# A change to a kernel

A Trainium2 kernel in Tile for eight cores. Each change is traced through the code before it is run; then its result is given, and at the end why.

## The inputs

From the reference program:

~~~python
kernel_name = 'mk_adaln_d1_jaxref_r8_d39bb7'
~~~

The reference program's inputs, by name, type and shape, before any split over the cores:

~~~text
L0_attn_x: bfloat16 [4, 1024, 128]
L0_attn_w_qkv: bfloat16 [384, 128]
L0_attn_w_proj: bfloat16 [128, 128]
L0_attn_b_proj: bfloat16 [128]
L0_ffn_g1: bfloat16 [128]
L0_ffn_g2: bfloat16 [128]
L0_ffn_wq: bfloat16 [128, 1024]
L0_ffn_wk: bfloat16 [128, 256]
L0_ffn_wv: bfloat16 [128, 256]
L0_ffn_wo: bfloat16 [1024, 128]
L0_ffn_router_w: bfloat16 [128, 8]
L0_ffn_router_b: bfloat16 [8]
L0_ffn_w1: bfloat16 [8, 128, 256]
L0_ffn_w2: bfloat16 [8, 128, 256]
L0_ffn_w3: bfloat16 [8, 256, 128]
L0_c: bfloat16 [4, 128]
L0_wmod: bfloat16 [128, 768]
~~~

## The kernel

This version passes the check below. Parts that the changes do not touch are left out, as marked.

~~~python
import numpy as np
import concourse.bass as bass
from concourse import mybir
from concourse.libnrt import (
    PhysicalAddress,
    get_dma_mask_from_physical,
    logical_to_physical_core_id,
)
DT = mybir.dt
F32, F32R, F16, BF16, U32 = DT.float32, DT.float32r, DT.float16, DT.bfloat16, DT.uint32
ACT = mybir.ActivationFunctionType
ALU = mybir.AluOpType
AX = mybir.AxisListType
ET = mybir.EngineType
CHIP = [list(range(8))]
SHIFT = 15.0
GROUPS = [[0], [1, 7], [2, 6], [3, 5], [4]]
def input_shard_spec():
    return {
        "L0_attn_x": (("core_a", "core_b"), None, None),
        "L0_c": (("core_a", "core_b"), None),
    }
def _tables():
# ... lines 24 to 37 left out
    for p in range(2):
        q = 8 * a + 4 * p + jj
        for slot in range(2):
            pp = p if slot == 0 else 1 - p
            k = 8 * a + 4 * pp + jj
            hid = np.where(k[None, :] <= q[:, None], 0.0, -60000.0)
            for half in range(2):
                mask[p, 64 * half : 64 * half + 64, 64 * slot : 64 * slot + 64] = hid
    import ml_dtypes
    lower = np.triu(np.ones((128, 128), np.float32), 1)
# ... lines 48 to 63 left out
    t32[:, 128:144] = np.tile(np.arange(8), 2)[None]
# ... lines 65 to 68 left out
def kernel(tc, ins, outs):
# ... lines 70 to 75 left out
    with ExitStack() as es:
        sb = es.enter_context(tc.tile_pool(name="sb", bufs=1))
        ps = es.enter_context(tc.tile_pool(name="ps", bufs=1, space=bass.MemoryType.PSUM))
        wk_pool = es.enter_context(tc.tile_pool(name="wk", bufs=2))
        def S(shape, dt, name, **kw):
            return sb.tile(shape, dt, name=name, **{"tag": name, **kw})
        def W(shape, dt, tag, bufs=2):
            return wk_pool.tile(shape, dt, name=tag, tag=tag, bufs=bufs)
        turn = [0]
        def P1(name, tag=None):
            if tag is None:
                turn[0] += 1
                tag = "op"[turn[0] % 2]
            return ps.tile([128, 512], F32, name=name, tag=tag, bufs=2)
        def P2(name):
            return ps.tile([128, 2, 512], F32, name=name, tag="S", bufs=2)
        V, G, A, T = nc.vector, nc.gpsimd, nc.scalar, nc.tensor
        mm = T.matmul
        PE_, AC_, DV_, PO_ = ET.PE, ET.Activation, ET.DVE, ET.Pool
# ... lines 95 to 128 left out
        dma(out=rope[:], in_=rope_d[:, :, :, :][bass.ds(par, 1)].rearrange("o q s u -> q (o s) u"))
        t16 = S([128, 1216], F16, "t16")
        dma(out=t16[:], in_=t16_d[:, :, :][bass.ds(pid, 1)].rearrange("o q u -> q (o u)"))
        maskt = t16[:, 0:128]
# ... lines 133 to 149 left out
        iota0 = t32[:, 128:144]
        iota1 = t32[:, 144:160]
        identb = S([128, 128], BF16, "identb")
        ones16 = S([128, 128], F16, "ones16")
        onesb = S([128, 128], BF16, "onesb")
        mhalf = S([128, 8], F32, "mhalf")
        warm = S([128, 1], F32, "warm")
        warmp = S([128, 1], F32, "warmp")
        onep = S([128, 1], F32, "onep")
        V.memset(onep[:], 1.0)
        shiftb = S([128, 1], F32, "shiftb")
        id2 = S([128, 64], F16, "id2")
        wqs = S([128, 1024], BF16, "wqs")
        wks = S([128, 256], BF16, "wks")
        G.memset(mhalf[:], -0.5)
        G.tensor_tensor(warmp[:], onep[:], mhalf[:, 0:1], op=ALU.pow)
        G.memset(onesb[:], 1.0)
        G.memset(wo[0:127, :, 128:129], 0.0)
        idle = S([128, 512], BF16, "idle")
        V.memset(idle[:], 0.0)
        def keep_warm(n, tag=None):
            p = P2("pidle")[:, 0, :] if tag == "S" else P1("pidle", tag)[:]
            for _ in range(n):
                mm(p, lhsT=idle[:, 0:128], rhs=idle[:], start=True, stop=True)
# ... lines 174 to 177 left out
        ce = S([128, 1], F32, "ce")
        half = {}
        def x_tile(eng, t):
            return xb16[t // 2 % 2][:, bass.ds((half[eng] if t < 4 else 2 - half[eng]) + t % 2, 1), :].rearrange("q o e -> q (o e)")
        def row(r):
            return r.rearrange("q (o e) -> q o e", o=1).to_broadcast([128, 4, 128])
# ... lines 184 to 188 left out
        def bn(t):
            V.bn_stats(st1[:, t, :], x_tile(V, t))
        def aggr(a):
            for t in range(a, a + 2):
                V.bn_aggr(mv1[:, t, :], st1[:, t, :])
        def ln_rstd(a):
            V.tensor_scalar(mv1[:, a : a + 2, 1], mv1[:, a : a + 2, 1], 1e-5, None, ALU.add)
            G.tensor_tensor(rs1[:, a : a + 2], mv1[:, a : a + 2, 1], mhalf[:, 0:2], op=ALU.pow)
        def ln_shift(a):
            V.scalar_tensor_tensor(nb1[:, a : a + 2], mv1[:, a : a + 2, 0], -1.0, rs1[:, a : a + 2], ALU.mult, ALU.mult)
        def ln_apply(t, act):
            if act:
                A.activation(xn[:, t, :], x_tile(A, t), ACT.Identity, bias=nb1[:, t : t + 1], scale=rs1[:, t : t + 1])
            else:
                V.tensor_scalar(xn[:, t, :], x_tile(V, t), mv1[:, t, 0:1], rs1[:, t : t + 1], ALU.subtract, ALU.mult)
# ... lines 204 to 206 left out
        D1 = S([128, 1], F32, "D1")
        sa16 = S([128, 1], F16, "sa16")
        Ah = S([128, 128], F16, "Ah")
        Al = S([128, 128], F16, "Al")
        sc1 = float(1.0 / np.sqrt(np.float32(8.0)))
        wT = S([128, 2, 128], BF16, "wT")
        avec = S([128, 2], F32, "avec")
        xTh = S([128, 1024], F16, "xTh")
        xTl = S([128, 1024], F16, "xTl")
        Qh = S([128, 512], F16, "Qh")
        Ql = S([128, 512], F16, "Ql")
        slb = S([128, 2, 128], BF16, "slb")
        own = slice(0, 512)
        def pxt_mm(pt, t):
            T.transpose(pt[:, 128 * (t % 4) : 128 * (t % 4) + 128], xn[:, t, :], identf)
        def xt_hi(pt, hf):
            A.activation(xTh[:, 512 * hf : 512 * hf + 512], pt[:], ACT.Copy, scale=D1[:])
        def xt_lo(pt, hf):
            cs = slice(512 * hf, 512 * hf + 512)
            V.scalar_tensor_tensor(xTl[:, cs], pt[:], D1[:], xTh[:, cs], ALU.mult, ALU.subtract)
        bound = S([128, 64], F32, "bound")
        rwf = S([128, 8], F32, "rwf")
# ... lines 229 to 232 left out
        def front():
            half[V] = V.partition_id() % 2 * 2
            A.activation(ce[:], cT[:], ACT.Exp, scale=-1.0)
            half[A] = A.partition_id() % 2 * 2
            bn(0)
            bn(1)
# ... lines 239 to 242 left out
            V.reciprocal(ce[:], ce[:])
            A.activation(cf[:], cT[:], ACT.Copy, scale=ce[:])
            A.activation(sl[:, 0:1], cT[:], ACT.Copy, scale=ce[:])
            A.activation(sl[:, 1:2], sl[:, 0:1], ACT.Identity, scale=-1.0, bias=cf[:])
            keep_warm(3, "p")
            pA = P1("pA", "o")
# ... lines 249 to 264 left out
            ln_apply(1, True)
            A.activation(Ah[:], pA[:, 0:128], ACT.Copy, scale=sc1)
            ln_apply(2, True)
            aggr(6)
# ... lines 269 to 304 left out
            xt_lo(pt1, 1)
            A.activation(Qh[:], pq, ACT.Identity, bias=avec[:, 0:1])
            pT = ps.tile([128, 2, 128], BF16, name="pT", tag="p", bufs=2)
            T.transpose(pT[:, 0, :], wqkv[:, 2, :], identb[:])
            T.transpose(pT[:, 1, :], wp[:], identb[:])
            V.scalar_tensor_tensor(Ql[:], pq, avec[:, 0:1], Qh[:], ALU.add, ALU.subtract)
            A.copy(wT[:], pT[:])
            G.tensor_scalar(gcol[:], gc16[:], float(np.sqrt(128.0)), None, ALU.mult)
            for hf in range(2):
                r = slice(64 * hf, 64 * hf + 64)
# ... lines 315 to 326 left out
        rb = S([128, 128], F32, "rb")
        wpg = S([128, 2, 128], F16, "wpg")
        wpgf = S([128, 128], F32, "wpgf")
        xbase = S([128, 4, 128], F32, "xbase")
        def modulate_mm():
            pmb = P1("pmb", "o")
            for k in range(2):
                mm(pmb[:], lhsT=slb[:, k, :], rhs=wmod[:, 256:768], start=(k == 0), stop=(k == 1))
            A.copy(mods[:], pmb[:].rearrange("q (i e) -> q i e", i=4))
        def modulate1():
            V.tensor_scalar(gt[:], gview, 0.0, 2.0, ALU.is_ge, ALU.mult)
            V.scalar_tensor_tensor(ab[:], gview, -1.0, gview, ALU.mult, ALU.max)
        def modulate2():
            V.tensor_scalar(gview, ab[:], 0.25, None, ALU.max)
            V.scalar_tensor_tensor(gview, gt[:], 1.0, gview, ALU.subtract, ALU.mult)
            G.tensor_tensor(wpgf[:], wpT, ga, op=ALU.mult)
            G.tensor_copy(wpg[:, 0, :], wpgf[:])
            G.tensor_tensor(wpg[:, 1, :], wpgf[:], wpg[:, 0, :], op=ALU.subtract)
# ... lines 345 to 357 left out
        g2gb = S([128, 128], F32, "g2gb")
        w3g = S([128, 8, 2, 128], F16, "w3g")
        V1 = S([128, 8, 256], F32R, "V1")
        x1 = S([128, 4, 128], F32, "x1")
        eps_root = float(np.sqrt(128e-6))
        hhx = S([128, 4, 129], F32, "hhx")
        G.memset(hhx[:, :, 128:129], eps_root)
        hh = hhx[:, :, 0:128]
        tn = S([128, 4, 128], F32, "tn")
        tT = S([128, 2, 512], F16, "tT")
        tP = S([128, 2, 512], F16, "tP")
        mx = S([128, 4], F32, "mx")
        rsum = S([128, 4], F32, "rsum")
# ... lines 371 to 374 left out
        def values1(hf):
            pvv = P1("pvv", "o")
            for t in range(4):
                kb = 4 * hf + t
                for i, xt in enumerate((xTh, xTl)):
                    mm(pvv[:, 128 * t : 128 * t + 128], lhsT=xt[:, 128 * kb : 128 * kb + 128], rhs=wvT, start=(i == 0), stop=(i == 1))
            pvr = pvv[:].rearrange("q (t d) -> q t d", t=4)
            vs = V1[:, 4 * hf : 4 * hf + 4, :]
            A.copy(vs[:, :, 0:128], pvr)
            return pvr, vs
        def values2(pvr, vs):
            V.tensor_tensor(vs[:, :, 128:256], pvr, vs[:, :, 0:128].bitcast(F32), op=ALU.subtract)
        def scores1(j):
            qs = slice(128 * j, 128 * j + 128)
            sp = P2("s1")
            for hf in range(2):
                cs = slice(512 * hf, 512 * hf + 512)
                mm(sp[:, hf, :], lhsT=Qh[:, qs], rhs=xTh[:, cs], start=True, stop=False)
                mm(sp[:, hf, :], lhsT=Qh[:, qs], rhs=xTl[:, cs], start=False, stop=False)
            for hf in range(2):
                cs = slice(512 * hf, 512 * hf + 512)
                mm(sp[:, hf, :], lhsT=Ql[:, qs], rhs=xTh[:, cs], start=False, stop=True)
            V.tensor_reduce(mx[:, j : j + 1], sp[:], axis=AX.XY, op=ALU.max, negate=True)
            pe = W([128, 1024], F32, "big", bufs=4)
            return sp, pe
        def exp1(j, sp, pe):
            A.activation(pe[:], sp[:].rearrange("q a b -> q (a b)"), ACT.Exp, bias=mx[:, j : j + 1], accum_out=rsum[:, j : j + 1])
            return pe
        def flip1(j, pe):
            PT = W([128, 8, 128], F32R, "big", bufs=4)
# ... lines 405 to 417 left out
        def weigh1(j, PT):
            po = P1("po1", "o")
            for kb in range(8):
                mm(po[:, 0:256], lhsT=PT[:, kb, :], rhs=V1[:, kb, :], start=(kb == 0), stop=(kb == 7))
            return po
        def scale1(j, po):
            r = rsum[:, j : j + 1]
            on = W([128, 128], F32, "on1")
            onh = W([128, 2, 128], F16, "onh1")
            A.activation(onh[:, 0, :], po[:, 0:128], ACT.Copy, scale=r)
            V.scalar_tensor_tensor(on[:], po[:, 0:128], r, onh[:, 0, :], ALU.mult, ALU.subtract)
            return onh, on
        def scale2(j, po, onh, on):
            V.scalar_tensor_tensor(onh[:, 1, :], po[:, 128:256], rsum[:, j : j + 1], on[:], ALU.mult, ALU.add)
        def residual1(j, onh):
            p = P1("p2", "op"[j % 2])
            for i, (l, r) in enumerate(((0, 0), (0, 1), (1, 0))):
                mm(p[:, 0:128], lhsT=onh[:, l, :], rhs=wpg[:, r, :], start=(i == 0), stop=(i == 2))
            V.tensor_tensor(x1[:, j, :], p[:, 0:128], xbase[:, j, :], op=ALU.add)
        def rstd2(j):
            V.tensor_scalar(rs2[:, j : j + 1], mv2[:, j, 1:2], 1e-5, None, ALU.add)
            G.tensor_tensor(rs2[:, j : j + 1], rs2[:, j : j + 1], mhalf[:, 0:1], op=ALU.pow)
        def norm2(j):
            V.scalar_tensor_tensor(hh[:, j, :], hh[:, j, :], rs2[:, j : j + 1], sbr, ALU.mult, ALU.add)
        def square2(j):
            jk = W([128, 129], F32, "junk")
            A.activation(jk[:], hhx[:, j, :], ACT.Square, accum_out=ss2[:, j : j + 1])
            G.tensor_tensor(ss2[:, j : j + 1], ss2[:, j : j + 1], mhalf[:, 0:1], op=ALU.pow)
        def turned(i, j):
            return tT[:, i, :].rearrange("c (d j) -> c j d", j=4)[:, j, :]
        def turn2(j):
            p = P1("ptt", "op"[j % 2])
            T.transpose(p[:, 0:128], tn[:, j, :], identf)
            A.activation(turned(0, j), p[:, 0:128], ACT.Copy, scale=g1c)
            return p
        with tc.manual_schedule(engines={PE_, AC_, DV_, PO_}):
# ... lines 454 to 483 left out
        G.tensor_tensor(g2gb[:], rows16[:, 1, :], gb, op=ALU.mult)
        G.tensor_scalar(g2gb[:], g2gb[:], float(np.sqrt(128.0)), None, ALU.mult)
        gathered = [S([128, 8, 256], BF16, f"gathered{half}", tag=("xn", "gathered")[half]) for half in range(2)]
        with tc.collective(replica_groups=CHIP, shared_outs=[tP[:]], sems=1, alternate_barrier_sems=True) as cc:
            for arm in tc.SwitchCoreId([ET.Pool], n=128):
# ... lines 489 to 492 left out
        def rotary(p1, p2, slot, eng=None):
            c, s = rope[:, 2 * slot, :], rope[:, 2 * slot + 1, :]
            m1 = W([128, 512], F32, "m1", bufs=5)
            m2 = W([128, 512], F32, "m2")
            V.tensor_tensor(m1[:], p1[:], c, op=ALU.mult)
            V.tensor_tensor(m2[:], p2[:], s, op=ALU.mult)
            (eng or G).tensor_tensor(m1[:], m1[:], m2[:], op=ALU.add)
            return m1[:].rearrange("c (k u) -> c k u", u=64)
        def raw_begin(w, blk, t, tag):
            p = proj(w, blk, t, tag)
            raw = W([128, 512], F32, "raw")
            swp = W([128, 512], F32, "swp")
            A.copy(raw[:], p[:])
            for h in range(2):
                for k in range(2):
                    a, b = 64 * h + 32 * k, 64 * h + 32 * (1 - k)
                    dma(out=swp[a : a + 32, :], in_=raw[b : b + 32, :])
            return raw, swp
        def raw_cos(rs, slot, eng):
            m1 = W([128, 512], F32, "m1", bufs=5)
            eng.tensor_tensor(m1[:], rs[0][:], rope[:, 2 * slot, :], op=ALU.mult)
            return m1, rs[1]
        def raw_sin(rs, slot):
            V.tensor_tensor(rs[1][:], rs[1][:], rope[:, 2 * slot + 1, :], op=ALU.mult)
            G.tensor_tensor(rs[0][:], rs[0][:], rs[1][:], op=ALU.add)
            return rs[0][:].rearrange("c (k u) -> c k u", u=64)
        def split(mv, hi, lo, eng=None):
            A.copy(hi, mv)
            (eng or G).tensor_tensor(lo, mv, hi, op=ALU.subtract)
        def proj(w, blk, t, tag, p=None):
            p = P1("pj", tag) if p is None else p
            for i in range(2):
                mm(p[:], lhsT=w[:, 128 * blk : 128 * blk + 128], rhs=t[:, i, :], start=(i == 0), stop=(i == 1))
            return p
        kh = S([128, 2, 8, 2, 64], F16, "kh")
        kl = S([128, 2, 8, 2, 64], F16, "kl")
        tB = S([128, 2, 8, 128], F16, "tB")
        def gather_t(slot, t, eng):
            for i in range(2):
                eng(tB[:, i, :, 64 * slot : 64 * slot + 64], t[:, i, :].rearrange("c (k u) -> c k u", u=64))
        def k_rot(m, slot, tag, eng):
            t = (tT, tP)[slot]
            return rotary(proj(wk, m, t, tag), proj(wks, m, t, tag), slot, eng)
        def k_split(mv, m, slot, eng=None):
            split(mv, kh[:, m, :, slot, :], kl[:, m, :, slot, :], eng)
        def attend_all(safe):
            qh = S([128, 8, 512], F16, "qh", tag="b2")
            ql = S([128, 8, 512], F16, "ql", tag="b3")
            va = S([128, 8, 4, 128], F32R, "va", tag="b1")
            V.memset(va[:, :, :, 127:128].bitcast(F32), 1.0)
            def q_rot(blk, tag, eng):
                return rotary(proj(wq, blk, tT, tag), proj(wqs, blk, tT, tag), 0, eng)
            def q_split(mv, blk):
                split(mv, *(t[:, blk, :].rearrange("c (k u) -> c k u", u=64) for t in (qh, ql)))
            def values_mm(kp, tag):
                p = P1("pvp", tag)
                for kk in range(2):
                    kb = 2 * kp + kk
                    for i in range(2):
                        mm(p[:, 256 * kk : 256 * kk + 256], lhsT=tB[:, i, kb, :], rhs=wv[:], start=(i == 0), stop=(i == 1))
                return p
            def value_views(kp, p):
                return p[:].rearrange("q (k h v) -> q k h v", k=2, h=4), va[:, 2 * kp : 2 * kp + 2, :, :]
            def values_hi(kp, p):
                pr, dst = value_views(kp, p)
                A.copy(dst[:, :, :, 0:64], pr)
            def values_lo(kp, p):
                pr, dst = value_views(kp, p)
                V.tensor_tensor(dst[:, :, :, 64:127], pr[:, :, :, 0:63], dst[:, :, :, 0:63].bitcast(F32), op=ALU.subtract)
            def values(kp, tag):
                p = values_mm(kp, tag)
                values_hi(kp, p)
                values_lo(kp, p)
# ... lines 566 to 571 left out
            def row_max(blk):
                m = blk % 2
                D = S([128, 512], BF16, "Dmax")
# ... lines 575 to 591 left out
            def scores(blk, gi, D):
# ... lines 593 to 607 left out
                if D is None:
                    A.activation(pe[:, :, 0:off], sp[:, :, 0:off], ACT.Exp, scale=0.125, bias=shiftb[:])
                else:
                    A.activation(pe[:, :, 0:off], sp[:, :, 0:off], ACT.Exp, scale=0.125)
                return parts, pe
            def hide(parts, pe):
                for kb, o, n in parts:
                    d = pe[:, :, o : o + 64]
                    V.tensor_tensor(d, d.bitcast(F32), bound[:].rearrange("q (o u) -> q o u", o=1).to_broadcast([128, 2, 64]), op=ALU.min)
            def weigh(blk, gi, parts, pe, oo):
                m = blk % 2
                for kb, o, n in parts:
                    for h in range(2):
                        mm(oo[h][:, 64 * kb : 512], lhsT=va[:, kb, 2 * m + h, :], rhs=pe[:, h, o : o + n], start=(kb == 0), stop=(gi == 4), skip_group_check=True)
# ... lines 622 to 643 left out
            def project(blk, h, pair, wide=False):
                pys = []
                both = P2("pyw") if wide else None
                for jp in range(2):
                    pyv = (both[:, jp, 0:258] if wide else P1("py", "p")[:, 0:258]).rearrange("q (j e) -> q j e", j=2)
                    for jj in range(2):
                        for i, o_ in enumerate(pair):
                            mm(pyv[:, jj, :], lhsT=o_[:, 2 * jp + jj, :], rhs=wo[:, 2 * blk + h, :], start=(i == 0), stop=(i == 1))
                    pys.append(pyv)
                return pys
            def add_head(blk, h, pys, spread_=False):
# ... lines 655 to 658 left out
                for j in range(4):
                    py, ri = pys[j // 2][:, j % 2, 0:128], rinv[:, head, j : j + 1]
                    if spread_ and j >= 2:
                        t_ = W([128, 128], F32, "on1")
                        A.activation(t_[:], py, ACT.Copy, scale=ri)
                        G.tensor_tensor(acc[:, j, :], t_[:], base[:, j, :], op=ALU.add)
                    else:
# ... lines 666 to 669 left out
            with tc.manual_schedule(engines={PE_, AC_, DV_, PO_}):
# ... lines 671 to 674 left out
                    def keys(t, c):
                        return t[:].rearrange("c (k u) -> c k u", u=64)[:, c]
# ... lines 677 to 683 left out
                    def part(out_, in_, table, c):
                        V.tensor_tensor(keys(out_, c), keys(in_, c), keys(table, c), op=ALU.mult)
                    def join(a, b, c, eng):
                        eng.tensor_tensor(keys(a, c), keys(a, c), keys(b, c), op=ALU.add)
                    def k_high(a, slot, c):
                        hi, lo = kh[:, 0, c, slot, :], kl[:, 0, c, slot, :]
                        A.copy(hi, keys(a, c))
                        return lo, keys(a, c), hi
# ... lines 692 to 742 left out
                        todo[n].append((wk, 1, (tT, tP)[slot], slot, None))
                rows, work, ready = {}, [], []
                def finish(item, mv):
                    w, blk_, t, slot, dst = item
                    if dst is None:
                        k_split(mv, blk_, slot)
                    else:
                        q_split(mv, blk_)
                for i, (n, blk, gi) in enumerate(items):
                    cur = nxt
                    if i + 1 < len(items):
                        n2, b2, g2 = items[i + 1]
                        if safe and g2 == 0:
                            Ds[b2] = row_max(b2)
                        nxt = scores(b2, g2, Ds.get(b2))
                    if gi == 0:
                        oo = (P1("oA", "o"), P1("oB", "o"))
                        if n == 0:
                            values(3, "p")
                            rs1_ = raw_cos(rs1_, 0, G)
                        else:
                            work = [(it, raw_begin(*it[0:3], "p")) for it in todo.get(n, [])]
                    if n == 0 and gi == 1:
                        values(1, "p")
                        values(2, "p")
                    if n == 0 and gi == 2:
                        work = [(it, raw_begin(*it[0:3], "p")) for it in todo[0]]
                    turn_ = {(5, 3): (4, 0), (6, 0): (4, 1), (6, 3): (5, 0), (7, 0): (5, 1), (7, 3): (6, 0), (7, 4): (6, 1)}.get((n, gi))
                    if 0 < n < 5 and gi in (1, 3):
                        turn_ = (n - 1, gi // 2)
                    late = gi == 1
                    for k in range(2):
                        if turn_ is not None and late == k:
                            pys = project(order[turn_[0]], turn_[1], rows[turn_[0]][turn_[1]], n == 7 and gi == 4)
                        if k == 0:
                            weigh(blk, gi, *cur, oo)
                    if gi < 4:
                        hide(*nxt)
                    if n > 0 and gi == 0:
                        ready.extend((it, raw_sin(rs, it[3])) for it, rs in later)
                    if turn_ is not None:
                        add_head(order[turn_[0]], turn_[1], pys, n == 7 and gi == 3)
                    if n == 0 and gi == 0:
                        mv1_ = raw_sin(rs1_, 0)
                    if n == 0 and gi == 1:
                        finish(it1, mv1_)
                    if gi in (1, 2) and ready:
                        finish(*ready.pop(0))
                    if gi == 3:
                        work = [(it, raw_cos(rs, it[3], G if k == 0 else V)) for k, (it, rs) in enumerate(work)]
                    if 3 <= n <= 6 and gi == 3 and not safe:
                        for e in (2 * n - 6, 2 * n - 5):
                            G.tensor_tensor(w3g[:, e], w3[:, e], gb.rearrange("q (o e) -> q o e", o=1).to_broadcast([128, 2, 128]), op=ALU.mult)
                    if gi == 4:
                        rows[n] = done = evac(oo, n == 7, nxt, work[0:1], ready)
                        later, work = work[1:], []
                    if n == 7 and gi == 0 and not safe:
                        for g_ in gathered:
                            G.memset(g_[:], 0.0)
                keep_warm(2, "S")
                pys = []
                for h in range(2):
                    for jp in range(2):
                        py = P1("py", "po"[h])[:, 0:258].rearrange("q (j e) -> q j e", j=2)
                        for jj in range(2):
                            for i, o_ in enumerate(done[h]):
                                mm(py[:, jj, :], lhsT=o_[:, 2 * jp + jj, :], rhs=wo[:, 14 + h, :], start=(i == 0), stop=(i == 1))
                        pys.append(py)
                keep_warm(3, "S")
                for h in range(2):
                    for jp in range(2):
                        V.reciprocal(rinv[:, 14 + h, 2 * jp : 2 * jp + 2], pys[2 * h + jp][:, :, 128])
                    for j in range(4):
                        py, ri = pys[2 * h + j // 2][:, j % 2, 0:128], rinv[:, 14 + h, j : j + 1]
                        if h == 0 and j >= 2:
                            t_ = W([128, 128], F32, "on1")
                            A.activation(t_[:], py, ACT.Copy, scale=ri)
                            G.tensor_tensor(acc[:, j, :], t_[:], acc[:, j, :], op=ALU.add)
                        else:
                            V.scalar_tensor_tensor(acc[:, j, :], py, ri, acc[:, j, :], ALU.mult, ALU.add)
            return accx, rinv
        ov = out[:, :, :].rearrange("b (d k h j) e -> h k d b (j e)", k=2, h=2, j=2)
        def moe(accx, rinv):
            acc = accx[:, :, 0:128]
            four = [128, 4, 2, 8]
            def over8(a):
                return a.rearrange("q j (k o) -> q j k o", o=1).to_broadcast(four)
            def over4(a):
                return a.rearrange("q (o k x) -> q o k x", o=1, k=2).to_broadcast(four)
            def flat(a):
                return a[:].rearrange("q j k x -> q j (k x)")
            def over_channels(p, col):
                for j in range(4):
                    mm(p[:, 128 * j : 128 * j + 128], lhsT=col(j).to_broadcast([128, 128]), rhs=identb[:], start=True, stop=True)
                return p
            yT = S([128, 512], F32, "yT")
            yT16 = S([128, 512], F16, "yT16")
            msq = S([128, 4], F32, "msq")
            rstd = S([128, 4], F32, "rstd")
            lg = S([128, 4, 8], F32, "lg")
            mx8 = S([128, 4, 8], F32, "mx8")
            ix8 = S([128, 4, 8], U32, "ix8")
            oh = S(four, F32, "oh12")
            ohc = S(four, F32, "ohc")
            ohs = S(four, F32, "ohs")
            ohv = S(four, F32, "ohv")
            cnt = S([128, 32], BF16, "cnt")
            okr = S([128, 64], F32, "okr")
            oks = S([128, 1], F32, "oks")
            call = S([128, 8, 32], BF16, "call")
            sc = S([128, 4, 2], F32, "sc")
            sw = S([128, 4, 2], F32, "sw")
            base = S([128, 4, 128], F32, "base")
            ag = S([128, 4, 128], F32, "ag")
            cum = S([128, 4, 16], F32, "cum")
            val = S([128, 4, 16], F32, "val")
            best = S([128, 4, 1], F16, "best")
            rst16 = S([128, 4], F16, "rst16")
            yR = S([128, 512], F16, "yR")
            B = S([128, 512], F16, "B")
            kept = S([128, 4, 16], F32, "kept")
            wy = S([128, 4], F32, "wy")
            wx = S([128, 4], F32, "wx")
            mk = S([128, 8, 512], F16, "mk", tag="b2")
            xm = S([128, 8, 512], F16, "xm", tag="b3")
            gm = S([128, 2, 8, 512], F16, "gm", tag="b1")
            fo = [S([128, 2, 128], BF16, f"fo{half}") for half in range(2)]
            G.memset(cnt[:], 0.0)
            with tc.manual_schedule(engines={PE_, AC_, DV_, PO_}):
                jk = W([128, 129], F32, "junk")
                for t in range(4):
                    A.activation(jk[:], accx[:, t, :], ACT.Square, accum_out=msq[:, t : t + 1])
                for c in (slice(0, 2), slice(2, 4)):
                    G.tensor_tensor(rstd[:, c], msq[:, c], mhalf[:, 0:2], op=ALU.pow)
                G.tensor_tensor(base[:], acc, row(gb), op=ALU.mult)
                G.tensor_tensor(base[:], base[:], x1[:], op=ALU.add)
                r4 = rstd[:].rearrange("q (j o) -> q j o", o=1)
                pt = [P1("pyt", "po"[k]) for k in range(2)]
                for j in range(4):
                    T.transpose(pt[j // 2][:, 128 * (j % 2) : 128 * (j % 2) + 128], acc[:, j, :], identf)
                rflat = rinv[:].rearrange("q h j -> q (h j)")
                V.tensor_scalar(okr[:], rflat, 1e-35, None, ALU.is_ge)
                A.copy(yT[:, 0:256], pt[0][:, 0:256])
                V.tensor_copy(yT[:, 256:512], pt[1][:, 0:256])
                keep_warm(2, "S")
                pl = P1("pl", "o")
                for j in range(4):
                    mm(pl[:, 8 * j : 8 * j + 8], lhsT=yT[:, 128 * j : 128 * j + 128], rhs=rwg[:], start=True, stop=True)
                V.scalar_tensor_tensor(okr[:], rflat, 1e28, okr[:], ALU.is_le, ALU.mult)
                V.tensor_reduce(oks[:], okr[:], axis=AX.X, op=ALU.add)
                V.tensor_scalar(cnt[:, 16:17], oks[:], 63.5, None, ALU.is_lt)
                A.activation(yT16[:], yT[:], ACT.Copy, scale=g2c)
                A.copy(rst16[:], rstd[:])
                pR = over_channels(P2("pover")[:, 0, :], lambda j: rst16[:, j : j + 1])
                keep_warm(8, "o")
                V.tensor_tensor(lg[:], pl[:, 0:32].rearrange("q (j x) -> q j x", j=4), r4.to_broadcast([128, 4, 8]), op=ALU.mult)
                V.tensor_tensor(lg[:], lg[:], rbf[:].rearrange("q (o x) -> q o x", o=1).to_broadcast([128, 4, 8]), op=ALU.add)
                for j in range(4):
                    V.max(mx8[:, j, :], lg[:, j, :])
                for j in range(4):
                    V.max_index(ix8[:, j, :], mx8[:, j, :], lg[:, j, :])
                V.tensor_tensor(oh[:], over4(iota0), over8(ix8[:, :, 0:2]), op=ALU.is_equal)
                with nc.allow_low_precision(reason="counts of at most four are exact"):
                    V.tensor_reduce(cnt[:, 0:16], oh[:].rearrange("q j k x -> q (k x) j"), axis=AX.X, op=ALU.add)
                V.tensor_tensor(sc[:, :, 0], mx8[:, :, 1], mx8[:, :, 0], op=ALU.subtract)
                A.activation(sc[:, :, 1], sc[:, :, 0], ACT.Exp)
                A.activation(warm[:], sc[:, 0, 0:1], ACT.Gelu)
                V.tensor_copy(ohc[:, 0], oh[:, 0])
                V.tensor_tensor(ohv[:], oh[:], over4(iota1), op=ALU.mult)
                for j in range(1, 4):
                    V.tensor_tensor(ohc[:, j], ohc[:, j - 1], oh[:, j], op=ALU.add)
                V.tensor_tensor(ohc[:, :, 1, :], ohc[:, :, 1, :], ohc[:, :, 0, :], op=ALU.add)
                V.tensor_tensor(ag[:], acc, row(g2gb[:]), op=ALU.mult)
            with tc.collective(replica_groups=CHIP, shared_outs=[call[:]], sems=1) as cc:
                inc = cc.remote_dma_broadcast_einops(call[:], cnt[:], remote_sem=cc.sems[0], repeat="R p f -> S p R f")
                cc.wait_inc(cc.sems[0], inc, acquire=[call[:]])
            with tc.manual_schedule(engines={PE_, AC_, DV_, PO_}):
                pc = P1("pc", "p")
                for r in range(8):
                    cr = count[:, 128 * r : 128 * r + 128]
                    mm(pc[:, 0:16], lhsT=cr, rhs=call[:, r, 0:16], start=(r == 0), stop=False, skip_group_check=True)
                    mm(pc[:, 8:16], lhsT=cr, rhs=call[:, r, 0:8], start=False, stop=(r == 7), skip_group_check=True)
                mm(pc[:, 16:24], lhsT=onesb[:], rhs=call[:, :, 16], start=True, stop=True, skip_group_check=True)
                keep_warm(2, "o")
                V.tensor_tensor(cum[:], flat(ohc), pc[:, 0:16].rearrange("q (o x) -> q o x", o=1).to_broadcast([128, 4, 16]), op=ALU.add)
                V.scalar_tensor_tensor(val[:], cum[:], 512.0, flat(ohv), ALU.is_lt, ALU.mult)
                with nc.allow_low_precision(reason="expert numbers are exact"):
                    V.tensor_reduce(best[:], val[:], axis=AX.X, op=ALU.max)
                pB = over_channels(P1("pover", "p"), lambda j: best[:, j, :])
                keep_warm(4, "o")
                V.tensor_tensor(yR[:], yT16[:], pR[:], op=ALU.mult)
                for c in (slice(0, 256), slice(256, 512)):
                    A.copy(B[:, c], pB[:, c])
                badf = S([128, 1], F32, "badf")
                badi = S([128, 1], DT.int32, "badi")
                pab = P2("pab")
                pq = [P2("pq")[:, 0, :], P1("pq1", "o")]
                halves = [slice(0, 256), slice(256, 512)]
                def spread(e, half):
                    cs = halves[half]
                    V.tensor_scalar(mk[:, e, cs], B[:, cs], float(e + 1), None, ALU.is_equal)
                    next(steps, lambda: None)()
                    V.tensor_tensor(xm[:, e, cs], mk[:, e, cs], yR[:, cs], op=ALU.mult)
                def hidden(e):
                    for hb in range(2):
                        for k, w in enumerate((w1, w2)):
                            mm(pab[:, k, halves[hb]], lhsT=w[:, e, 128 * hb : 128 * hb + 128], rhs=xm[:, e, 0:256], start=(e == 0 and hb == 0), stop=(e == 7), skip_group_check=True)
                def hidden_quarter(e, g):
                    for k, w in enumerate((w1, w2)):
                        for hb in range(2):
                            o = 128 * (2 * k + hb)
                            mm(pq[g][:, o : o + 128], lhsT=w[:, e, 128 * hb : 128 * hb + 128], rhs=xm[:, e, 256 + 128 * g : 384 + 128 * g], start=(e == 0 and o == 0), stop=(e == 7), skip_group_check=True)
                def gelu_in(srcs, between=None):
                    a1s = [W([128, 256], F32, "a1", bufs=4) for _ in srcs]
                    gels = [W([128, 256], F16, "gel", bufs=4) for _ in srcs]
                    for t_, (a_, b_) in zip(a1s, srcs):
                        A.copy(t_[:], a_)
                    if between is not None:
                        between()
                    for t_, (a_, b_) in zip(a1s, srcs):
                        V.tensor_tensor(t_[:], t_[:], b_, op=ALU.mult)
                    for t_, g_ in zip(a1s, gels):
                        A.activation(g_[:], t_[:], ACT.Gelu)
                    return gels
                def select(hb, cs, gel, e0, n, eng):
                    g_ = gel.rearrange("q (o t) -> q o t", o=1).to_broadcast([128, n, cs.stop - cs.start])
                    eng.tensor_tensor(gm[:, hb, e0 : e0 + n, cs], mk[:, e0 : e0 + n, cs], g_, op=ALU.mult)
                outputs = [0] * 4
                def output(js, hb, e0, n):
                    for j in js:
                        for e in range(e0, e0 + n):
                            outputs[j] += 1
                            mm(py[j][:, 0:128], lhsT=gm[:, hb, e, 128 * j : 128 * j + 128], rhs=w3g[:, e, hb, :], start=(outputs[j] == 1), stop=(outputs[j] == 16))
                def finish(half):
                    for jj in range(2):
                        j = 2 * half + jj
                        V.scalar_tensor_tensor(fo[half][:, jj, :], py[j][:, 0:128], wy[:, j : j + 1], base[:, j, :], ALU.mult, ALU.add)
                steps = iter((
                    lambda: V.tensor_scalar(sw[:, :, 0], sc[:, :, 1], 1.0, None, ALU.add),
                    lambda: V.reciprocal(sw[:, :, 0], sw[:, :, 0]),
                    lambda: V.tensor_tensor(sw[:, :, 1], sc[:, :, 1], sw[:, :, 0], op=ALU.mult),
                    lambda: V.tensor_tensor(ohs[:], oh[:], over8(sw[:]), op=ALU.mult),
                    lambda: V.scalar_tensor_tensor(kept[:], cum[:], 512.0, flat(ohs), ALU.is_lt, ALU.mult),
                    lambda: V.tensor_reduce(wy[:], kept[:], axis=AX.X, op=ALU.add),
                    lambda: V.tensor_scalar(wx[:], wy[:], -1.0, 1.0, ALU.mult, ALU.add),
                    lambda: V.tensor_tensor(wx[:], wx[:], rstd[:], op=ALU.mult),
                    lambda: V.tensor_reduce(badf[:], pc[:, 16:24], axis=AX.X, op=ALU.add),
                    lambda: V.tensor_copy(badi[:], badf[:]),
                ))
                for e in range(8):
                    spread(e, 0)
                    hidden(e)
                for e in range(4):
                    spread(e, 1)
                    for g in range(2):
                        hidden_quarter(e, g)
                for j in range(2):
                    A.activation(ag[:, j, :], ag[:, j, :], ACT.Copy, scale=wx[:, j : j + 1])
                G.tensor_tensor(base[:, 0:2, :], base[:, 0:2, :], ag[:, 0:2, :], op=ALU.add)
                def more_base():
                    for j in range(2, 4):
                        A.activation(ag[:, j, :], ag[:, j, :], ACT.Copy, scale=wx[:, j : j + 1])
                gels = [g_[:] for g_ in gelu_in([(pab[:, 0, h_], pab[:, 1, h_]) for h_ in halves], more_base)]
                for e in range(4, 8):
                    spread(e, 1)
                    hidden_quarter(e, 0)
                for e in range(4, 8):
                    hidden_quarter(e, 1)
                py = [P1("py3", "p"), P1("py3", "o"), P1("py3", "p"), P2("py3")[:, 0, :]]
                quarters = [slice(256, 384), slice(384, 512)]
                first = halves[0]
                select(0, first, gels[0], 4, 4, G)
                select(1, first, gels[1], 5, 3, G)
                G.tensor_tensor(base[:, 2:4, :], base[:, 2:4, :], ag[:, 2:4, :], op=ALU.add)
                select(0, first, gels[0], 0, 4, V)
                output((0, 1), 0, 0, 4)
                gq = gelu_in([(pq[0][:, 0:256], pq[0][:, 256:512])])
                select(1, first, gels[1], 0, 5, V)
                output((0, 1), 0, 4, 4)
                output((0, 1), 1, 0, 5)
                gq += gelu_in([(pq[1][:, 0:256], pq[1][:, 256:512])])
                hid = [slice(0, 128), slice(128, 256)]
                output((0, 1), 1, 5, 3)
                select(1, quarters[1], gq[1][:, hid[1]], 4, 4, G)
                select(0, quarters[0], gq[0][:, hid[0]], 0, 8, V)
                output((2,), 0, 0, 8)
                select(1, quarters[0], gq[0][:, hid[1]], 0, 8, V)
                output((2,), 1, 0, 8)
                finish(0)
                output((3,), 1, 4, 4)
                for e in (0, 4):
                    select(0, quarters[1], gq[1][:, hid[0]], e, 4, V)
                    output((3,), 0, e, 4)
                select(1, quarters[1], gq[1][:, hid[1]], 0, 4, V)
                output((3,), 1, 0, 4)
                finish(1)
            with tc.collective(replica_groups=CHIP, shared_outs=[g_[:] for g_ in gathered], sems=2, alternate_barrier_sems=True) as cc:
                for arm in tc.SwitchCoreId([ET.Pool], n=256):
                    lg_ = arm.logical
                    r = lg_ % 8
                    ph0 = logical_to_physical_core_id(lg_ - r, arm.node_id_4, trn_type="TRN2")
                    me = arm.pa.phys
                    pa = PhysicalAddress.from_phys(ph0)
                    mask = get_dma_mask_from_physical(me, ph0)
                    use = [i for i in range(16) if mask >> i & 1][:8]
                    for half in range(2):
                        cc.remote_dma(gathered[half][:, r, :], fo[half][:].rearrange("d j e -> d (j e)"), remote_sem=cc.sems[half], pid=pa.pnc, routing_id=pa.rid, dma_engine_mask=sum(1 << i for i in use))
                    if r == 0:
                        for half in range(2):
                            cc.wait_inc(cc.sems[half], 64, acquire=[gathered[half][:]])
            for half in range(2):
                for k in range(2):
                    (nc.sync, nc.scalar)[k].dma_start(out=ov[half, k], in_=gathered[half][:].rearrange("d (b k) f -> k d b f", k=2)[k])
            return badi
        badi = moe(*attend_all(False))
        bad = nc.values_load(badi[0:1, 0:1], min_val=0, max_val=1024)
        with tc.If(bad > 0):
            moe(*attend_all(True))
~~~

## The check

Each version is built for the chip and then run in the instruction-level simulator with its race detector on. The run must end, and the outputs must be finite and agree with the reference within bounds. A version can fail by a data race, a semaphore race, a deadlock, NaN or inf, wrong values, a read of memory that it has not written, or a refusal by the build. The simulator fills memory that was never written with NaN and refuses most reads of bytes that still belong to an earlier tile. Tile gives a tile its slot at its first write; tiles of one tag take their slots in the order in which the code first writes them, while other ready work may be reordered; a deadlock over slots is found when the kernel is built.

## Change 1, to the kernel above

~~~diff
--- before.py
+++ after.py
@@ -940,7 +940,8 @@
                 halves = [slice(0, 256), slice(256, 512)]
                 def spread(e, half):
                     cs = halves[half]
-                    V.tensor_scalar(mk[:, e, cs], B[:, cs], float(e + 1), None, ALU.is_equal)
+                    if half == 0:
+                        V.tensor_scalar(mk[:, e, cs], B[:, cs], float(e + 1), None, ALU.is_equal)
                     next(steps, lambda: None)()
                     V.tensor_tensor(xm[:, e, cs], mk[:, e, cs], yR[:, cs], op=ALU.mult)
                 def hidden(e):
@@ -996,6 +997,11 @@
                     spread(e, 1)
                     for g in range(2):
                         hidden_quarter(e, g)
+                for e0 in range(0, 8, 2):
+                    away = W([128, 2, 256], F16, "away")
+                    for k in range(2):
+                        A.activation(away[:, k, :], B[:, 256:512], ACT.Abs, scale=-1.0, bias=iota1[:, e0 + k : e0 + k + 1])
+                    A.activation(mk[:, e0 : e0 + 2, 256:512], away[:], ACT.Relu, scale=-1.0, bias=onep[:])
                 for j in range(2):
                     A.activation(ag[:, j, :], ag[:, j, :], ACT.Copy, scale=wx[:, j : j + 1])
                 G.tensor_tensor(base[:, 0:2, :], base[:, 0:2, :], ag[:, 0:2, :], op=ALU.add)
@@ -1016,8 +1022,8 @@
                 G.tensor_tensor(base[:, 2:4, :], base[:, 2:4, :], ag[:, 2:4, :], op=ALU.add)
                 select(0, first, gels[0], 0, 4, V)
                 output((0, 1), 0, 0, 4)
+                select(1, first, gels[1], 0, 5, V)
                 gq = gelu_in([(pq[0][:, 0:256], pq[0][:, 256:512])])
-                select(1, first, gels[1], 0, 5, V)
                 output((0, 1), 0, 4, 4)
                 output((0, 1), 1, 0, 5)
                 gq += gelu_in([(pq[1][:, 0:256], pq[1][:, 256:512])])
~~~

### Trace

1. The diff, in order.
 - Hunk 1: `spread` writes `mk[:, e, cs]` on DVE only when `half == 0`. The step from `steps` and the `xm` product stay.
 - Hunk 2: after the loop `for e in range(4): spread(e, 1)`, ACT writes `away` (new tag, 2 slots, [128, 2, 256] F16) and then `mk[:, e0 : e0 + 2, 256:512]` for e0 = 0, 2, 4, 6. It reads `B`, `iota1` and `onep`.
 - Hunk 3: `select(1, first, gels[1], 0, 5, V)` moves ahead of the first `gq = gelu_in(...)`.

2. Who now writes `mk[:, e, 256:512]`? `halves[1]` is `slice(256, 512)`. Formerly each `spread(e, 1)` wrote its 256 columns and read them back in `V.tensor_tensor(xm[:, e, cs], mk[:, e, cs], yR[:, cs], op=ALU.mult)`. Now the only writer is `A.activation(mk[:, e0 : e0 + 2, 256:512], away[:], ACT.Relu, ...)`.

3. Does that writer come before every reader?
 - The loop of eight calls `spread(e, 0)`: e = 0 writes `mk[:, 0, 0:256]`, e = 7 writes `mk[:, 7, 0:256]`. Columns 256:512 remain untouched in all eight rows.
 - Next is `for e in range(4): spread(e, 1)`. At e = 0 the guard is false, a step may run, and DVE reads `mk[:, 0, 256:512]`. At e = 2 it reads `mk[:, 2, 256:512]`, and at e = 3 `mk[:, 3, 256:512]`.
 - The ACT loop is written after this loop, so its first Relu, covering rows 0 and 1, comes later in the traced order.
 
 Dependencies follow the order in which accesses are traced. A later write gives the earlier read a write-after-read edge, so ACT waits for DVE rather than the reverse. The four reads therefore precede their writes on every schedule.

4. What bytes do those reads find? `mk = S([128, 8, 512], F16, "mk", tag="b2")`, and `qh` is also [128, 8, 512] F16 under `tag="b2"` in a pool of one buffer. Each takes 8 × 512 × 2 = 8192 bytes per partition. The slot passes to `mk` at its first write, `mk[:, 0, 0:256]`. Bytes 512 to 1023 of row 0 were last written for `qh`, an earlier tile, and `mk` never writes them before the read. The simulator refuses exactly such a read. It is the `xm` product of `spread(0, 1)`.

5. Could the remaining rows close it? `for e in range(4, 8): spread(e, 1)` follows the ACT loop, so rows 4 to 7 are written first, by the passes e0 = 4 and e0 = 6. Rows 0 to 3 are not covered by that order.

6. Are the new ACT operands legal and the arithmetic right? ACT computes func(scale·in + bias), so `away` is |bias − B|, and Relu gives max(0, 1 − `away`). With bias e + 1 this is 1 on a match and 0 for other whole numbers. `iota1` is `t32[:, 144:160]`; its filling line is left out. `onep` is set by `V.memset(onep[:], 1.0)`. The [128, 1] pointer biases and SBUF operands are forms the Trainium skill lists for ACTIVATE, and it names abs and relu as filler in every table set.

7. Do the `away` slots block? Four tiles share two slots. Tile e0 = 4 waits for the Relu of e0 = 0, which is earlier on ACT, so no cycle arises. Growth is 2 × 1024 bytes per partition, small, and the total cannot be formed from the printed lines.

8. Does the moved `select` break anything? It reads `mk[:, 0:5, 0:256]` and `gels[1]`, both produced earlier, and writes `gm[:, 1, 0:5, 0:256]`, which G's `select(1, first, gels[1], 5, 3, G)` does not touch. Its reader `output((0, 1), 1, 0, 5)` still follows. In `gelu_in`, the ACT copy of `pq[0]` depends on nothing from this `select`; the DVE product is merely queued behind it. The `gel` and `a1` tags have 4 slots for 2 + 1 + 1 tiles, so no reuse wait appears within the call.

9. Is `wx` still ready? `spread` still advances `steps` on all calls: the eighth call, `spread(7, 0)`, runs the product with `rstd`. The `ag` scalings come later, so this closes.

10. Weighing: the space, slot, operand and reorder questions show no printed failure. The read in `spread(0, 1)` is certain on every schedule: `mk[:, 0, 256:512]` still carries `qh` bytes when DVE reads it, and a wrong `xm` would only follow if that read were let through. The forecast is a refusal of a read of bytes not written for this tile.

Verdict before the run: it reads memory that it has not written, or goes out of bounds (chance of passing: 3 in 100).

### Result

The version read memory that it had not written, or went out of bounds.

~~~text
concourse.bass_interp.WorkerFailure: Worker process crashed during simulation: 1 (exit code 1), 2 (exit code 1), 3 (exit code 1), 4 (exit code 1), 5 (exit code 1), 6 (exit code 1), 7 (exit code 1), 8 (exit code 1)
Worker 1 raised RuntimeError: Attempt to read data for sbuf tensor mk_2137 (id: 266) accessed memory that's potentially conflicting with
- qh_771 (line 81, id: 110)
(The other workers' errors are in this exception's `raised`, and on stderr.)
~~~

## Trying a fix

Steps 3 and 4 found this fault: worker 1's `mk_2137` (id 266) is the `mk` that `spread(0, 1)` reads, and `qh_771` (id 110, line 81, the `return` in `S`) is the earlier `b2` tile. The ACT writes must precede `for e in range(4)`.

~~~diff
--- before.py
+++ after.py
@@ -994,8 +994,4 @@
                     spread(e, 0)
                     hidden(e)
-                for e in range(4):
-                    spread(e, 1)
-                    for g in range(2):
-                        hidden_quarter(e, g)
                 for e0 in range(0, 8, 2):
                     away = W([128, 2, 256], F16, "away")
@@ -1003,4 +999,8 @@
                         A.activation(away[:, k, :], B[:, 256:512], ACT.Abs, scale=-1.0, bias=iota1[:, e0 + k : e0 + k + 1])
                     A.activation(mk[:, e0 : e0 + 2, 256:512], away[:], ACT.Relu, scale=-1.0, bias=onep[:])
+                for e in range(4):
+                    spread(e, 1)
+                    for g in range(2):
+                        hidden_quarter(e, g)
                 for j in range(2):
                     A.activation(ag[:, j, :], ag[:, j, :], ACT.Copy, scale=wx[:, j : j + 1])
~~~

All eight rows of `mk[:, :, 256:512]` are now written by four Relu passes before any `spread(e, 1)` reads them. The passes need only `B`, `iota1`, `onep`, earlier `away` slots and `mk`'s own slot, which `qh` held earlier, so ACT never waits for the later DVE products and no cycle forms. Space is unchanged from a version that built. The open risk is a wrong mask: `iota1` likely holds 1 to 8, but its filling line is left out. That risk is small. Chance of passing: 92 in 100.

The patched version passed the check.

The run confirms that the patch cures the fault: the `mk` columns are written before `spread(e, 1)` reads them; the patched version was not run on a chip. The Relu passes stay on ACT, and the moved `select` keeps its new place on DVE. The patch gives up the passes' old place behind four `spread(e, 1)` calls: DVE now waits there for ACT. Only the passes e0 = 0 and 2 had to move; 4 and 6 could have stayed.

## Why change 1 failed

The deciding rule comes from the checker, and the message bears it out: most reads are refused while their bytes still belong to an earlier tile, and this one was. Before the change each `spread(e, 1)` wrote its own columns of `mk` before the product read them.

A chip would be harmed as well: by the code, `xm` would hold products with stale `qh` values, giving wrong hidden sums (not run).

The trace in hindsight. The forecast was right, and steps 3 and 4 decided it.

Recounted: 8 × 512 × 2 = 8192 bytes; columns 256:512 of row 0 are bytes 512 to 1023; `away` is 2 × 256 × 2 = 1024 bytes a slot; the `gel` tag gets 2 + 1 + 1 = 4 tiles; the `wx` product is the eighth of `steps`.

Step 6 left the filling of `iota1` open. The patched version uses the same Abs and Relu lines, so its pass shows that the masks are right within the check's bounds. It also contains the moved `select`, in line with step 8.

To carry over. When a write shared by two halves of a buffer is guarded and the other half's write moves to another engine, list every reader of that half and check that the new write is traced before the first one, especially where the tile reuses an earlier tile's slot.
